# A change to a kernel

A Trainium2 kernel in raw Bass. Each change is traced through the code before it is run; then its result is given, and at the end why.

## The inputs

From the reference program:

~~~python
kernel_name = 'mk_adaln_d1_jaxref_r2_9c056e'
~~~

The reference program's inputs, by name, type and shape:

~~~text
L0_attn_x: float32 [8, 1024, 512]
L0_attn_wq: float32 [4, 512, 128]
L0_attn_wk: float32 [4, 512, 128]
L0_attn_wv: float32 [4, 512, 128]
L0_attn_wo: float32 [512, 512]
L0_ffn_W1: float32 [512, 2048]
L0_ffn_b1: float32 [2048]
L0_ffn_W2: float32 [2048, 512]
L0_ffn_b2: float32 [512]
L0_c: float32 [8, 512]
L0_wmod: float32 [512, 3072]
~~~

## The kernel

This version passes the check below. Parts that the changes do not touch are left out, as marked.

~~~python
from contextlib import ExitStack
import numpy as np
import concourse.bass as bass
from concourse import mybir
F32 = mybir.dt.float32
F32R = mybir.dt.float32r
BF16 = mybir.dt.bfloat16
ALU = mybir.AluOpType
ACT = mybir.ActivationFunctionType
AX = mybir.AxisListType
P = 128
B, T, D = 8, 1024, 512
H, DH = 4, 128
INTER = 2048
KB = D // P
NT = T // P
IB = INTER // P
ROT = DH // 2
HALF = ROT // 2
QKV = 3 * DH
EPS = 1e-5
GATE_MIN = 0.25
MASKED = -1e30
STEPS = H * NT
CHUNKS = NT + NT // 2
GT = 4
GROUPS = NT // GT
SA, CA, GA, SB, CB, GB, B2G = range(7)
WO_STEP = [1, 2, 4, 5, 7, 8, 10, 11]
LN_STEP = [17, 19, 21, 23, 25, 26, 28, 30]
TAIL_STEPS = 14
# ... lines 32 to 36 left out
def p_column(i):
    return P * (i * (i + 1) // 2)
def chunks_of(i):
    return [2 * i, 2 * i + 1] if i < NT // 2 else [NT // 2 + i]
class Step:
    def __init__(self, b, k, kind):
        self.b, self.k, self.kind = b, k, kind
        self.h, self.i = divmod(k, NT)
        self.n = b * STEPS + k
        self.scores = kind != "tail"
        self.project = self.has_project(k)
        self.natural = (kind not in ("first", "tail")) if k == 0 else self.has_project(k - 1)
        self.turn = kind != "tail" if k < 2 else self.has_project(k - 2)
        self.out = [j for j, s in enumerate(WO_STEP) if s == k] if kind != "first" else []
    def has_project(self, k):
        return self.kind in ("first", "middle") or (self.kind == "last" and k < STEPS - NT)
    def has_chunk(self, s):
        if s < NT:
            return not (self.kind == "first" and self.h == 0 or self.kind == "tail" and self.h > 0)
        return self.kind != "tail"
    def chunk_count(self, s):
        return self.b * (H * CHUNKS) + self.h * CHUNKS + s + 1 - NT
    def chunk(self, s):
        if s < 0:
            return 0, GT - 1, (self.h + 1) % 2
        if s < NT:
            return 1, s, (self.h + 1) % 2
        return 0, s - NT, self.h % 2
    def w1_pieces(self, schedule):
        before = 0 if self.kind == "last" else len(schedule["last"])
        return [before + m for m, k in enumerate(schedule.get(self.kind, [])) if k == self.k]
    def ln(self, step):
        known = self.kind in ("first", "middle") and self.k - step in LN_STEP
        return LN_STEP.index(self.k - step) if known else None
def batch_rows(engine, body):
    body(0, "first", STEPS)
    with engine.Fori(1, B - 1) as b:
        body(b, "middle", STEPS)
    body(B - 1, "last", STEPS)
    body(B, "tail", TAIL_STEPS)
def wait_alone(engine, semaphore, value, passed, at_least):
    value = value if isinstance(value, int) else engine.to_reg(value)
    engine.wait_ge(passed, at_least)
    engine.wait_ge(semaphore, value)
def prepare(nc, t, mod_table, w):
    with ExitStack() as ctx:
        def sb(name, shape, dt=F32):
            return ctx.enter_context(nc.sbuf_tensor(name, shape, dt))
        def sem(name):
            return ctx.enter_context(nc.semaphore(name))
        stage = sb("weight_stage", [P, 3, KB, H, DH])
        wmod = sb("wmod_stage", [P, KB, 6 * D])
        mask = sb("mask", [P, P])
        c_cols = sb("c_cols", [P, KB, B])
        e_cols = sb("e_cols", [P, KB, B])
        d_cols = sb("d_cols", [P, KB, B])
        r_cols = sb("r_cols", [P, KB, B])
        silu = sb("silu", [P, KB, B])
        rows = sb("mod_rows", [B, 7, D])
        b2_rows = sb("b2_rows", [B, D])
        mag = sb("gate_magnitude", [B, 2, D])
        sign = sb("gate_sign", [B, 2, D])
        acc = [ctx.enter_context(nc.psum_tensor(f"mod_acc{r}", [P, D], F32)) for r in range(6)]
        c_in = sem("c_loaded")
        const_in = sem("tables_loaded")
        wmod_in = [sem(f"wmod{k}_loaded") for k in range(KB)]
        stage_in = [sem(f"stage{j}_loaded") for j in range(3)]
        hi_made = sem("weight_hi_made")
        exp_done = sem("exp_done")
        chain = sem("vector_chain")
        silu_done = sem("silu_done")
        acc_done = sem("mod_rows_multiplied")
        shifts_done = sem("shift_rows_done")
        rows_done = sem("mod_rows_done")
        stored = sem("mod_rows_stored")
        finish = [GA, GB, CA, CB, SA, SB]
        block = ctx.enter_context(nc.Block())
        def parts(j, kb):
            cols = slice(j * DH, (j + 1) * DH)
            return w["wqkv_hi"][:, kb, :, cols], w["wqkv_lo"][:, kb, :, cols], 1.0 / DH if j == 0 else 1.0
        @block.sync
        def _(sp):
            for kb in range(KB):
                sp.dma_start(c_cols[:, kb, :], t["c"][:, kb * P:(kb + 1) * P].rearrange("b p -> p b"),
                             allow_slow_non_contiguous=True).then_inc(c_in, 16)
            for k in range(KB):
                sp.dma_start(wmod[:, k, :], t["wmod"][k * P:(k + 1) * P, :]).then_inc(wmod_in[k], 16)
            sp.dma_start(b2_rows[:], t["b2"].rearrange("(a d) -> a d", a=1).to_broadcast([B, D])).then_inc(const_in, 16)
            sp.dma_start(w["ident"][:], t["ident"]).then_inc(const_in, 16)
            sp.dma_start(mask[:], t["mask"]).then_inc(const_in, 16)
            for j, name in enumerate(("wq", "wk", "wv")):
                for kb in range(KB):
                    sp.dma_start(stage[:, j, kb, :, :],
                                 t[name][:, kb * P:(kb + 1) * P, :].rearrange("h p k -> p h k")).then_inc(stage_in[j], 16)
            sp.dma_start(w["cos"][:], t["cos"]).then_inc(const_in, 16)
            sp.dma_start(w["sin"][:], t["sin"]).then_inc(const_in, 16)
            sp.wait_ge(shifts_done, 2)
            sp.wait_ge(rows_done, 1)
            sp.dma_start(mod_table, rows[:]).then_inc(stored, 16)
            sp.wait_ge(const_in, 16 * 5)
            sp.wait_ge(stored, 16)
        @block.scalar
        def _(act):
            def weights_high(j):
                act.wait_ge(stage_in[j], 16 * KB)
                for kb in range(KB):
                    hi, _, factor = parts(j, kb)
                    act.activation(hi, stage[:, j, kb, :, :], ACT.Copy, scale=factor).then_inc(hi_made, 1)
            act.wait_ge(c_in, 16 * KB)
            act.activation(e_cols[:], c_cols[:], ACT.Exp, scale=-1.0).then_inc(exp_done, 1)
            weights_high(0)
            weights_high(1)
            for r in (SA, SB):
                act.wait_ge(acc_done, finish.index(r) + 1)
                act.activation(rows[:, r, :], acc[r][0:B, :], ACT.Copy).then_inc(shifts_done, 1)
            weights_high(2)
        @block.vector
        def _(dve):
            n = [0]
            def link(ins):
                n[0] += 1
                ins.then_inc(chain, 1)
                dve.wait_ge(chain, n[0])
            def weights_low(j):
                for kb in range(KB):
                    hi, lo, factor = parts(j, kb)
                    dve.wait_ge(hi_made, j * KB + kb + 1)
                    dve.scalar_tensor_tensor(out=lo, in0=stage[:, j, kb, :, :], scalar=factor,
                                             in1=hi.bitcast(F32), op0=ALU.mult, op1=ALU.subtract)
            dve.wait_ge(exp_done, 1)
            link(dve.tensor_scalar(d_cols[:], e_cols[:], 1.0, None, ALU.add))
            link(dve.reciprocal(r_cols[:], d_cols[:]))
            dve.tensor_tensor(silu[:], c_cols[:], r_cols[:], ALU.mult).then_inc(silu_done, 1)
            weights_low(0)
            weights_low(1)
            for j, r in enumerate((GA, GB)):
                dve.wait_ge(acc_done, finish.index(r) + 1)
                dve.tensor_scalar(mag[:, j, :], acc[r][0:B, :], -1.0, None, ALU.mult)
                link(dve.tensor_scalar(sign[:, j, :], acc[r][0:B, :], 0.0, 2.0, ALU.is_ge, ALU.mult))
                link(dve.tensor_tensor(mag[:, j, :], acc[r][0:B, :], mag[:, j, :], ALU.max))
                link(dve.tensor_scalar(mag[:, j, :], mag[:, j, :], GATE_MIN, None, ALU.max))
                link(dve.scalar_tensor_tensor(out=rows[:, r, :], in0=sign[:, j, :], scalar=-1.0,
                                              in1=mag[:, j, :], op0=ALU.add, op1=ALU.mult))
            for r in (CA, CB):
                dve.wait_ge(acc_done, finish.index(r) + 1)
                dve.tensor_scalar(rows[:, r, :], acc[r][0:B, :], 1.0, None, ALU.add)
            dve.wait_ge(const_in, 16 * 5)
            dve.tensor_tensor(rows[:, B2G, :], rows[:, GB, :], b2_rows[:], ALU.mult).then_inc(rows_done, 1)
            dve.tensor_copy(w["ident16"][:], w["ident"][:])
            dve.tensor_copy(w["mask16"][:], mask[:])
            weights_low(2)
        @block.tensor
        def _(pe):
            pe.wait_ge(silu_done, 1)
            for k in range(KB):
                pe.wait_ge(wmod_in[k], 16)
                for r in finish:
                    ins = pe.matmul(acc[r][0:B, :], silu[:, k, :], wmod[:, k, r * D:(r + 1) * D],
                                    start=(k == 0), stop=(k == KB - 1))
                    if k == KB - 1:
                        ins.then_inc(acc_done, 1)
def attention(nc, t, mod_table, x1, w, w1):
    x_tiles = t["x"].rearrange("b (i p) d -> b i p d", p=P)
    x1_tiles = x1.rearrange("b (i p) d -> b i p d", p=P)
    with ExitStack() as ctx:
        def sb(name, shape, dt=F32):
            return ctx.enter_context(nc.sbuf_tensor(name, shape, dt))
        def psum(name, shape):
            return ctx.enter_context(nc.psum_tensor(name, shape, F32))
        def sem(name):
            return ctx.enter_context(nc.semaphore(name))
        def pair(name, shape):
            return sb(name + "_hi", shape, F32R), sb(name + "_lo", shape, F32R)
        wqkv_hi, wqkv_lo, wo_hi, wo_lo = w["wqkv_hi"], w["wqkv_lo"], w["wo_hi"], w["wo_lo"]
        ident = w["ident"]
        hT_hi, hT_lo = w["hT_hi"], w["hT_lo"]
        qT_hi, qT_lo = pair("qT", [P, T])
# ... lines 214 to 288 left out
        def ln_tile(b, i):
            if isinstance(b, int) and b == 0:
                return probs[:, i * D:(i + 1) * D]
            return x_ln[:, i % 2, :]
        wo_stage = oT[:, :, 0:D]
        def w1_piece(matrix, m):
            kb, c = divmod(m * W1_PIECE, INTER)
            return matrix[:, kb, c:c + W1_PIECE]
        block = ctx.enter_context(nc.Block())
        @block.sync
        def _(sp):
            def load_w1(m):
                if m == 0:
                    sp.wait_ge(qkv_done, B * STEPS)
                if m >= W1_STAGES:
                    sp.wait_ge(w1_lo_made, m - W1_STAGES + 1)
                kb, c = divmod(m * W1_PIECE, INTER)
                sp.dma_start(w1["stage"][:, m % W1_STAGES, :],
                             t["W1"][kb * P:(kb + 1) * P, c:c + W1_PIECE]).then_inc(w1_in[m % W1_STAGES], 16)
            def load_ln(b, i):
                sp.wait_ge(ln_turned, b * NT + i - 1)
                sp.dma_start(x_ln[:, i % 2, :], x_tiles[b, i]).then_inc(x_ln_in[i % 2], 16)
            def load_ln_rows(b):
                if not (isinstance(b, int) and b == 0):
                    sp.wait_ge(normed, b * NT)
                sp.dma_start(row_ca[:], mod_table[b, CA, :].partition_broadcast(P)).then_inc(ln_rows_in, 16)
                sp.dma_start(row_sa[:], mod_table[b, SA, :].partition_broadcast(P)).then_inc(ln_rows_in, 16)
            def load_ga(b):
                if not (isinstance(b, int) and b == 0):
                    sp.wait_ge(gated_done, b * NT)
                sp.dma_start(row_ga[:], mod_table[b, GA, :].partition_broadcast(P)).then_inc(ga_in, 16)
            def load_res(b, i):
                if not (isinstance(b, int) and b == 0 and i < 2):
                    sp.wait_ge(x1_out[i % 2], b * (NT // 2 * 16) + i // 2 * 16)
                sp.dma_start(x_res[:, i % 2, :], x_tiles[b, i]).then_inc(x_res_in[i % 2], 16)
            def store(b, i):
                wait_alone(sp, x1_done, b * NT + i + 1, ga_in, 16)
                sp.dma_start(x1_tiles[b, i], x_res[:, i % 2, :]).then_inc(x1_out[i % 2], 16)
            for i in range(NT):
                if i == 2:
                    load_ln_rows(0)
                sp.dma_start(ln_tile(0, i), x_tiles[0, i]).then_inc(x_first_in[i], 16)
            for kb in range(KB):
                sp.dma_start(wo_stage[:, kb, :], t["wo"][kb * P:(kb + 1) * P, :]).then_inc(wo_in, 16)
            def body(b, kind, steps):
                for k in range(steps):
                    st = Step(b, k, kind)
                    if k == 1 and kind in ("first", "middle"):
                        load_ln_rows(b + 1)
                    for j in [j for j, s in enumerate(WO_STEP) if kind != "first" and s + 1 == k]:
                        store(b - 1, j)
                        if j + 2 < NT:
                            load_res(b - 1, j + 2)
                    if k == WO_STEP[-1] + 2 and kind != "tail":
                        load_ga(b)
                        load_res(b, 0)
                        load_res(b, 1)
                    t_ln = st.ln(-3)
                    if t_ln is not None:
                        load_ln(b + 1, t_ln)
                    for m in st.w1_pieces(W1_LOAD):
                        load_w1(m)
            batch_rows(sp, body)
            for j in range(2):
                sp.wait_ge(x1_out[j], 16 * B * NT // 2)
        @block.tensor
        def _(pe):
            def three(out, a_hi, a_lo, b_hi, b_lo, start, stop):
                pe.matmul(out, a_hi, b_hi, start=start, stop=False)
                pe.matmul(out, a_hi, b_lo, start=False, stop=False)
                return pe.matmul(out, a_lo, b_hi, start=False, stop=stop)
# ... lines 360 to 370 left out
            def turn(n, i):
                pe.wait_ge(rotated, n + 1)
                if not (isinstance(n, int) and n == 0):
                    pe.wait_ge(qk_lo_done, n)
                pe.transpose(turn_ps[:, 0:P], nat[:, i % 2, 0:DH], ident[:])
                pe.transpose(turn_ps[:, P:2 * P], nat[:, i % 2, DH:2 * DH], ident[:]).then_inc(turned, 1)
            def scores(st):
                i, par = st.i, st.h % 2
# ... lines 379 to 443 left out
            def body(b, kind, steps):
                for k in range(steps):
                    st = Step(b, k, kind)
                    i = st.i
                    nb, nh = (b + 1, 0) if st.h == H - 1 else (b, st.h + 1)
                    if kind == "tail" and k >= NT:
                        for j in st.out:
                            output(b - 1, j)
                        continue
                    if st.scores:
                        scores(st)
                    todo = chunks_of(i)
                    slot(st, todo[0])
                    if st.ln(0) is not None:
                        turn_ln(b + 1, st.ln(0))
                    if st.project:
                        project(nb, nh, i, range(0, KB // 2))
                    if st.turn:
                        turn(st.n + NT - 2, (i - 2) % NT)
                    if len(todo) > 1:
                        slot(st, todo[1])
                    if st.project:
                        project(nb, nh, i, range(KB // 2, KB))
                    for j in st.out:
                        output(b - 1, j)
            batch_rows(pe, body)
        @block.scalar
        def _(act):
            def natural(n, i):
                act.wait_ge(qkv_done, n + 1)
                if not (isinstance(n, int) and n < 2):
                    act.wait_ge(turned, n - 1)
                    act.wait_ge(v_lo_done, n - 1)
                act.activation(nat[:, i % 2, :], qkv_ps[:, 0:QKV], ACT.Copy).then_inc(nat_copied, 1)
            def v_high(n, i, par):
                act.wait_ge(nat_copied, n + 1)
                act.activation(v_hi[:, par, i, :], nat[:, i % 2, 2 * DH:QKV], ACT.Copy).then_inc(v_hi_done, 1)
            def oT_tile_hi_of(b, i):
                act.wait_ge(oT_done, b * (2 * H) + 2 * H - 1 + i // GT)
                if not (isinstance(b, int) and b == 0 and i == 0):
                    act.wait_ge(y_done, b * NT + i)
                act.activation(oT_tile_hi[:], oT[:, :, i * P:(i + 1) * P], ACT.Copy).then_inc(oT_hi_done, 1)
            def qk_hi(n, i, par):
                act.wait_ge(turned, n + 1)
                cols = slice(i * P, (i + 1) * P)
                act.activation(qT_hi[:, cols], turn_ps[:, 0:P], ACT.Copy)
                act.activation(kT_hi[:, par, cols], turn_ps[:, P:2 * P], ACT.Copy).then_inc(qk_hi_done, 1)
            def hT_hi_of(b, i):
                act.wait_ge(ln_turned, b * NT + i + 1)
                act.activation(hT_hi[:, :, i * P:(i + 1) * P], mix_ps[:].rearrange("p (k c) -> p k c", k=KB),
                               ACT.Copy).then_inc(hT_hi_done, 1)
            def w1_high(m):
                act.wait_ge(w1_in[m % W1_STAGES], 16 * (m // W1_STAGES + 1))
                act.activation(w1_piece(w1["hi"], m), w1["stage"][:, m % W1_STAGES, :],
                               ACT.Copy).then_inc(w1_hi_made, 1)
            def pT_hi_of(st, s):
                if s < CHUNKS and st.has_chunk(s):
                    group, j, _ = st.chunk(s)
                    c0 = max(0, j - GT * group) * P
                    act.wait_ge(pT_done, st.chunk_count(s))
                    act.activation(pT_hi[:, s % 2, c0:], pT_ps[s % 2][:, c0:], ACT.Copy).then_inc(pT_hi_done, 1)
            def attended(st, s):
                if st.has_chunk(s - 1):
                    group, _, _ = st.chunk(s - 1)
                    act.wait_ge(pv_done, st.chunk_count(s - 1))
                    head = (st.h - 1) % H
                    if st.kind == "first" and st.h == 0:
                        act.wait_ge(wo_lo_made, 1)
                    if head == 0 and not (st.kind == "first"):
                        act.wait_ge(oT_lo_done, (st.b - 1) * NT + (group + 1) * GT)
                    act.activation(oT[:, head, group * GT * P:(group + 1) * GT * P], o_ps[:],
                                   ACT.Copy).then_inc(oT_done, 1)
            def exps(st):
                i = st.i
                W = (i + 1) * P
                act.wait_ge(max_done, st.n + 1)
                act.activation(probs[:, p_column(i):p_column(i) + W], s_ps[:, 0:W], ACT.Exp,
                               bias=neg_max[:, i:i + 1], accum_out=row_sum[:, i:i + 1]).then_inc(exp_done, 1)
            for i in range(NT):
                hT_hi_of(0, i)
                if i > 0:
                    natural(i - 1, i - 1)
                    v_high(i - 1, i - 1, 0)
                if i > 1:
                    qk_hi(i - 2, i - 2, 0)
            natural(NT - 1, NT - 1)
            v_high(NT - 1, NT - 1, 0)
            act.wait_ge(wo_in, 16 * KB)
            act.activation(wo_hi[:], wo_stage, ACT.Copy).then_inc(wo_hi_made, 1)
            def body(b, kind, steps):
                for k in range(steps):
                    st = Step(b, k, kind)
                    i = st.i
                    todo = chunks_of(i)
                    if st.natural:
                        natural(st.n + NT - 1, (i - 1) % NT)
                    if kind == "tail" and k > NT // 2:
                        for j in st.out:
                            oT_tile_hi_of(b - 1, j)
                        for m in st.w1_pieces(W1_SPLIT):
                            w1_high(m)
                        continue
                    for j in st.out:
                        oT_tile_hi_of(b - 1, j)
                    pT_hi_of(st, todo[0])
                    if i == 0:
                        attended(st, 0)
                    if i == NT // 2:
                        attended(st, NT)
                    if st.natural:
                        v_high(st.n + NT - 1, (i - 1) % NT, (st.h + (i > 0)) % 2)
                    if st.ln(0) is not None:
                        hT_hi_of(b + 1, st.ln(0))
                    if st.scores:
                        exps(st)
                    if st.turn:
                        qk_hi(st.n + NT - 2, (i - 2) % NT, (st.h + (i > 1)) % 2)
                    if len(todo) > 1:
                        pT_hi_of(st, todo[1])
                    for m in st.w1_pieces(W1_SPLIT):
                        w1_high(m)
            batch_rows(act, body)
        @block.vector
        def _(dve):
            def ropes(n, i):
                dve.wait_ge(nat_copied, n + 1)
                if not (isinstance(n, int) and n == 0):
                    dve.wait_ge(rotated, n)
                qk = nat[:, i % 2, 0:2 * DH].rearrange("p (t c) -> p t c", t=2)
                even, odd = slice(0, HALF), slice(HALF, ROT)
                def table(name, part):
                    return w[name][:, i:i + 1, part].to_broadcast([P, 2, part.stop - part.start])
                dve.tensor_tensor(by_cos[:], qk[:, :, 0:ROT], table("cos", slice(0, ROT)), ALU.mult)
                dve.tensor_tensor(by_sin[:, :, even], qk[:, :, odd], table("sin", even), ALU.mult)
                dve.tensor_tensor(by_sin[:, :, odd], qk[:, :, even], table("sin", odd), ALU.mult).then_inc(ropes_done, 1)
            def rotate(n, i):
                dve.wait_ge(ropes_done, n + 1)
                qk = nat[:, i % 2, 0:2 * DH].rearrange("p (t c) -> p t c", t=2)
                dve.tensor_tensor(qk[:, :, 0:ROT], by_cos[:], by_sin[:], ALU.add).then_inc(rotated, 1)
            def v_low(n, i, par):
                dve.wait_ge(v_hi_done, n + 1)
                dve.tensor_tensor(v_lo[:, par, i, :], nat[:, i % 2, 2 * DH:QKV], v_hi[:, par, i, :].bitcast(F32),
                                  ALU.subtract).then_inc(v_lo_done, 1)
            def qk_lo(n, i, par):
                dve.wait_ge(qk_hi_done, n + 1)
                cols = slice(i * P, (i + 1) * P)
                dve.tensor_tensor(qT_lo[:, cols], turn_ps[:, 0:P], qT_hi[:, cols].bitcast(F32), ALU.subtract)
                dve.tensor_tensor(kT_lo[:, par, cols], turn_ps[:, P:2 * P], kT_hi[:, par, cols].bitcast(F32),
                                  ALU.subtract).then_inc(qk_lo_done, 1)
            def hT_lo_of(b, i):
                dve.wait_ge(hT_hi_done, b * NT + i + 1)
                dve.tensor_tensor(hT_lo[:, :, i * P:(i + 1) * P], mix_ps[:].rearrange("p (k c) -> p k c", k=KB),
                                  hT_hi[:, :, i * P:(i + 1) * P].bitcast(F32), ALU.subtract).then_inc(hT_lo_done, 1)
            def pT_lo_of(st, s):
                if s < CHUNKS and st.has_chunk(s):
                    group, j, _ = st.chunk(s)
                    c0 = max(0, j - GT * group) * P
                    dve.wait_ge(pT_hi_done, st.chunk_count(s))
                    dve.tensor_tensor(pT_lo[:, s % 2, c0:], pT_ps[s % 2][:, c0:], pT_hi[:, s % 2, c0:].bitcast(F32),
                                      ALU.subtract).then_inc(pT_lo_done, 1)
            def maxima(st):
                i = st.i
                dve.wait_ge(scores_done, st.n + 1)
                dve.tensor_reduce(neg_max[:, i:i + 1], s_ps[:, 0:(i + 1) * P], AX.X, ALU.max,
                                  negate=True).then_inc(max_done, 1)
            def inverse(st):
                dve.wait_ge(exp_done, st.n + 1)
                dve.reciprocal(inv_sum[:, st.i:st.i + 1], row_sum[:, st.i:st.i + 1]).then_inc(inv_done, 1)
            def normalise(st):
                i = st.i
                dve.wait_ge(inv_done, st.n + 1)
                p = probs[:, p_column(i):p_column(i + 1)]
                dve.tensor_scalar(p, p, inv_sum[:, i:i + 1], None, ALU.mult).then_inc(last_probs_done, 1)
            def ln_stats(b, i):
                if isinstance(b, int) and b == 0:
                    dve.wait_ge(x_first_in[i], 16)
                else:
                    dve.wait_ge(x_ln_in[i % 2], (b - 1) * (NT // 2 * 16) + (i // 2 + 1) * 16)
                dve.bn_stats(stats[:, i % 2, :], ln_tile(b, i)).then_inc(bn_done, 1)
                wait_alone(dve, bn_done, b * NT + i + 1, bn_done, 1)
                dve.bn_aggr(mean_var[:, i % 2, :], stats[:, i % 2, :]).then_inc(mv_done, 1)
            def ln_apply(b, i):
                x = ln_tile(b, i)
                if i == 0:
                    dve.wait_ge(ln_rows_in, b * 32 + 32)
                dve.wait_ge(mv_done, b * NT + i + 1)
                dve.scalar_tensor_tensor(out=x, in0=x, scalar=mean_var[:, i % 2, 0:1], in1=row_ca[:],
                                         op0=ALU.subtract, op1=ALU.mult).then_inc(scaled, 1)
                dve.wait_ge(scaled, b * NT + i + 1)
                dve.wait_ge(rstd_done, b * NT + i + 1)
                dve.scalar_tensor_tensor(out=x, in0=x, scalar=rstd[:, i % 2, :], in1=row_sa[:],
                                         op0=ALU.mult, op1=ALU.add).then_inc(normed, 1)
            def oT_tile_lo_of(b, i):
                dve.wait_ge(oT_hi_done, b * NT + i + 1)
                dve.tensor_tensor(oT_tile_lo[:], oT[:, :, i * P:(i + 1) * P], oT_tile_hi[:].bitcast(F32),
                                  ALU.subtract).then_inc(oT_lo_done, 1)
            def gate(b, i):
                dve.wait_ge(y_done, b * NT + i + 1)
                if i == 0:
                    dve.wait_ge(ga_in, b * 16 + 16)
                if not (isinstance(b, int) and b == 0 and i == 0):
                    dve.wait_ge(x1_done, b * NT + i)
                dve.tensor_tensor(gated[:], mix_ps[:], row_ga[:], ALU.mult).then_inc(gated_done, 1)
            ln_stats(0, 0)
            for i in range(NT + 2):
                if i + 1 < NT:
                    ln_stats(0, i + 1)
                if i < NT:
                    ln_apply(0, i)
                if i > 1:
                    ropes(i - 2, i - 2)
                    v_low(i - 2, i - 2, 0)
                    rotate(i - 2, i - 2)
                if i < NT:
                    hT_lo_of(0, i)
                if 2 < i <= NT:
                    qk_lo(i - 3, i - 3, 0)
            def body(b, kind, steps):
                for k in range(steps):
                    st = Step(b, k, kind)
                    i = st.i
                    todo = chunks_of(i)
                    if kind != "first":
                        for j in [j for j, s in enumerate(WO_STEP) if s + 1 == k]:
                            gate(b - 1, j)
                    if st.scores:
                        maxima(st)
                    if not (kind == "tail" and k > NT // 2):
                        pT_lo_of(st, todo[0])
                    for j in st.out:
                        oT_tile_lo_of(b - 1, j)
                    if st.natural:
                        ropes(st.n + NT - 1, (i - 1) % NT)
                        v_low(st.n + NT - 1, (i - 1) % NT, (st.h + (i > 0)) % 2)
                        rotate(st.n + NT - 1, (i - 1) % NT)
                    if st.scores:
                        inverse(st)
                        if i % GT == GT - 1:
                            normalise(st)
                    if st.ln(0) is not None:
                        hT_lo_of(b + 1, st.ln(0))
                    if st.turn:
                        qk_lo(st.n + NT - 2, (i - 2) % NT, (st.h + (i > 1)) % 2)
                    if len(todo) > 1 and not (kind == "tail" and k > NT // 2):
                        pT_lo_of(st, todo[1])
                    if st.ln(-1) is not None:
                        ln_apply(b + 1, st.ln(-1))
                    if st.ln(-2) is not None:
                        ln_stats(b + 1, st.ln(-2))
            batch_rows(dve, body)
        @block.gpsimd
        def _(pool):
            pool.memset(minus_half[:], -0.5).then_inc(half_set, 1)
            pool.wait_ge(half_set, 1)
            def normalise(st):
                i = st.i
                wait_alone(pool, inv_done, st.n + 1, half_set, 1)
                p = probs[:, p_column(i):p_column(i + 1)]
                pool.tensor_scalar(p, p, inv_sum[:, i:i + 1], None, ALU.mult).then_inc(probs_done, 1)
            def inverse_deviation(b, i):
                wait_alone(pool, mv_done, b * NT + i + 1, half_set, 1)
                pool.tensor_scalar(rstd[:, i % 2, :], mean_var[:, i % 2, 1:2], EPS, None, ALU.add).then_inc(eps_done, 1)
                pool.wait_ge(eps_done, b * NT + i + 1)
                pool.tensor_tensor(rstd[:, i % 2, :], rstd[:, i % 2, :], minus_half[:], ALU.pow).then_inc(rstd_done, 1)
            def residual(b, i):
                pool.wait_ge(gated_done, b * NT + i + 1)
                pool.wait_ge(x_res_in[i % 2], b * (NT // 2 * 16) + (i // 2 + 1) * 16)
                x = x_res[:, i % 2, :]
                pool.tensor_tensor(x, x, gated[:], ALU.add).then_inc(x1_done, 1)
            def w1_low(m):
                pool.wait_ge(w1_hi_made, m + 1)
                pool.tensor_tensor(w1_piece(w1["lo"], m), w1["stage"][:, m % W1_STAGES, :],
                                   w1_piece(w1["hi"], m).bitcast(F32), ALU.subtract).then_inc(w1_lo_made, 1)
            for i in range(NT):
                inverse_deviation(0, i)
            pool.wait_ge(wo_hi_made, 1)
            pool.tensor_tensor(wo_lo[:], wo_stage, wo_hi[:].bitcast(F32), ALU.subtract).then_inc(wo_lo_made, 1)
            def body(b, kind, steps):
                for k in range(steps):
                    st = Step(b, k, kind)
                    i = st.i
                    if kind != "first":
                        for j in [j for j, s in enumerate(WO_STEP) if s + 1 == k]:
                            residual(b - 1, j)
                    if st.scores and i % GT < GT - 1:
                        normalise(st)
                    t_ln = st.ln(-2)
                    if t_ln is not None:
                        inverse_deviation(b + 1, t_ln)
                    for m in st.w1_pieces(W1_SPLIT):
                        w1_low(m)
            batch_rows(pool, body)
def ffn(nc, t, mod_table, x1, out, w1, hT_hi, ident):
    x1_groups = x1.rearrange("b (g i p) d -> b g p i d", p=P, i=GT)
    out_groups = out.rearrange("b (g i p) d -> b g p i d", p=P, i=GT)
    N = GT * P
    LN_SLOT = [7, 9, 11, 13]
    with ExitStack() as ctx:
        def sb(name, shape, dt=F32):
            return ctx.enter_context(nc.sbuf_tensor(name, shape, dt))
        def psum(name):
            return ctx.enter_context(nc.psum_tensor(name, [P, 512], F32))
        def sem(name):
            return ctx.enter_context(nc.semaphore(name))
# ... lines 748 to 769 left out
        const_in = sem("ffn_tables_loaded")
# ... lines 771 to 795 left out
        PIECE = GT // 2
        PIECES = IB // PIECE
        W2_SPLIT = [[2], [3], [4, 5], [6, 7]]
        w2_blocks = t["W2"].rearrange("(q i p) d -> q p i d", p=P, i=PIECE)
        def stage(m):
            return x[:, 1, m % 2 * PIECE:(m % 2 + 1) * PIECE, :]
        block = ctx.enter_context(nc.Block())
        def groups(engine, body):
            body(0, 0, "first")
            body(0, 1, "middle")
            with engine.Fori(1, B - 1) as b:
                body(b, 0, "middle")
                body(b, 1, "middle")
            body(B - 1, 0, "middle")
            body(B - 1, 1, "last")
        def after(b, g):
            return (b, 1) if g == 0 else (b + 1, 0)
        def tiles(b, g):
            return b * (GROUPS * GT) + g * GT
        @block.sync
        def _(sp):
            def load_group(b, g):
                if not (isinstance(b, int) and b == 0):
                    sp.wait_ge(out_done[g], b * 16)
                sp.dma_start(x[:, g, :, :], x1_groups[b, g]).then_inc(x_in[g], 16)
            def load_ln_rows(b):
                if not (isinstance(b, int) and b == 0):
                    sp.wait_ge(normed, b * (GROUPS * GT))
                    sp.wait_ge(biased, b * (GROUPS * GT))
                for r, row in ((CB, row_cb), (SB, row_sb), (B2G, row_b2g)):
                    sp.dma_start(row[:], mod_table[b, r, :].partition_broadcast(P)).then_inc(ln_rows_in, 16)
            def load_gb(b):
                if not (isinstance(b, int) and b == 0):
                    sp.wait_ge(z_out, b * (GROUPS * GT))
                sp.dma_start(row_gb[:], mod_table[b, GB, :].partition_broadcast(P)).then_inc(gb_in, 16)
            def store(b, g):
                wait_alone(sp, summed, tiles(b, g) + GT, gb_in, 16)
                sp.dma_start(out_groups[b, g], x[:, g, :, :]).then_inc(out_done[g], 16)
            load_group(0, 0)
            load_ln_rows(0)
            sp.dma_start(b1_cols[:], t["b1"].rearrange("(i p) -> p i", p=P),
                         allow_slow_non_contiguous=True).then_inc(const_in, 16)
            for m in range(PIECES):
                if m >= 2:
                    sp.wait_ge(w2_made, m - 1)
                sp.dma_start(stage(m), w2_blocks[m]).then_inc(w2_in[m % 2], 16)
            load_gb(0)
            sp.wait_ge(w2_made, PIECES)
            load_group(0, 1)
            def body(b, g, kind):
                if kind != "first":
                    pb, pg = (b, 0) if g == 1 else (b - 1, 1)
                    store(pb, pg)
                    if g == 0:
                        load_gb(b)
                        load_group(b, 1)
                    elif not (isinstance(b, int) and b == B - 1):
                        load_group(b + 1, 0)
                if g == 0 and not (isinstance(b, int) and b == B - 1):
                    load_ln_rows(b + 1)
            groups(sp, body)
            store(B - 1, 1)
            for j in range(2):
                sp.wait_ge(out_done[j], 16 * B)
        @block.tensor
        def _(pe):
            def three(out_ps, a_hi, a_lo, b_hi, b_lo, start, stop):
                pe.matmul(out_ps, a_hi, b_hi, start=start, stop=False)
                pe.matmul(out_ps, a_hi, b_lo, start=False, stop=False)
                return pe.matmul(out_ps, a_lo, b_hi, start=False, stop=stop)
            def turn(b, g, j):
                n = tiles(b, g) + j
                pe.wait_ge(normed, n + 1)
                if not (isinstance(n, int) and n == 0):
                    pe.wait_ge(hT_lo_done, n)
                for kb in range(KB):
                    ins = pe.transpose(ln_ps[:, kb * P:(kb + 1) * P], xn[:, j % 2, kb * P:(kb + 1) * P], ident[:])
                ins.then_inc(ln_turned, 1)
            def up(b, g, i):
                n = b * (GROUPS * IB) + g * IB + i
                if i == 0:
                    pe.wait_ge(hT_lo_done, tiles(b, g) + GT)
                if not (isinstance(n, int) and n < 2):
                    pe.wait_ge(relu_done, n - 1)
                for kb in range(KB):
                    ins = three(a_ps[i % 2][:], w1_hi[:, kb, i * P:(i + 1) * P], w1_lo[:, kb, i * P:(i + 1) * P],
                                hT_hi[:, g, kb, :], hT_lo[:, g, kb, :], kb == 0, kb == KB - 1)
                ins.then_inc(a_done, 1)
            def down(b, g, i):
                n = b * (GROUPS * IB) + g * IB + i
                pe.wait_ge(a_lo_done, n + 1)
                for j in range(GT):
                    if i == 0 and not (isinstance(b, int) and b == 0 and g == 0):
                        pe.wait_ge(z_out, tiles(b, g) - GT + j + 1)
                    cols = slice(j * P, (j + 1) * P)
                    ins = three(z_ps[j][:], aT_hi[:, i % 2, cols], aT_lo[:, i % 2, cols],
                                w2_hi[:, i, :], w2_lo[:, i, :], i == 0, i == IB - 1)
                    if i == IB - 1:
                        ins.then_inc(z_done, 1)
                if i < IB - 1:
                    ins.then_inc(up_used, 1)
            for j in range(GT):
                turn(0, 0, j)
            def body(b, g, kind):
                for i in range(IB):
                    up(b, g, i)
                    if i > 0:
                        if kind == "first":
                            pe.wait_ge(w2_made, (i - 1) // PIECE + 1)
                        down(b, g, i - 1)
                    elif kind != "first":
                        pb, pg = (b, 0) if g == 1 else (b - 1, 1)
                        down(pb, pg, IB - 1)
                    if i in LN_SLOT and kind != "last":
                        turn(*after(b, g), LN_SLOT.index(i))
            groups(pe, body)
            down(B - 1, 1, IB - 1)
        @block.scalar
        def _(act):
            def hT_hi_of(b, g, j):
                act.wait_ge(ln_turned, tiles(b, g) + j + 1)
                act.activation(hT_hi[:, g, :, j * P:(j + 1) * P], ln_ps[:].rearrange("p (k c) -> p k c", k=KB),
                               ACT.Copy).then_inc(hT_hi_done, 1)
            def activate(b, g, i):
                n = b * (GROUPS * IB) + g * IB + i
                act.wait_ge(a_done, n + 1)
                if not (isinstance(n, int) and n < 2):
                    act.wait_ge(a_lo_done, n - 1)
                act.activation(relu[:, i % 2, :], a_ps[i % 2][:], ACT.Relu, bias=b1_cols[:, i:i + 1])
                act.activation(aT_hi[:, i % 2, :], a_ps[i % 2][:], ACT.Relu,
                               bias=b1_cols[:, i:i + 1]).then_inc(relu_done, 1)
            def w2_high(m):
                act.wait_ge(w2_in[m % 2], 16 * (m // 2 + 1))
                act.activation(w2_hi[:, m * PIECE:(m + 1) * PIECE, :], stage(m), ACT.Copy).then_inc(w2_hi_made, 1)
            for j in range(GT):
                hT_hi_of(0, 0, j)
            for m in range(2):
                w2_high(m)
            act.wait_ge(const_in, 16)
            def body(b, g, kind):
                for i in range(IB):
                    activate(b, g, i)
                    if kind == "first" and i < len(W2_SPLIT):
                        for m in W2_SPLIT[i]:
                            w2_high(m)
                    if i in LN_SLOT and kind != "last":
                        hT_hi_of(*after(b, g), LN_SLOT.index(i))
            groups(act, body)
        @block.vector
        def _(dve):
            def w2_low(m):
                blocks = slice(m * PIECE, (m + 1) * PIECE)
                dve.wait_ge(w2_hi_made, m + 1)
                dve.tensor_tensor(w2_lo[:, blocks, :], stage(m), w2_hi[:, blocks, :].bitcast(F32),
                                  ALU.subtract).then_inc(w2_made, 1)
            def ln_stats(b, g, j):
                n = tiles(b, g) + j
                if j == 0:
                    dve.wait_ge(x_in[g], b * 16 + 16)
                dve.bn_stats(stats[:, j % 2, :], x[:, g, j, :]).then_inc(bn_done, 1)
                wait_alone(dve, bn_done, n + 1, bn_done, 1)
                dve.bn_aggr(mean_var[:, j % 2, :], stats[:, j % 2, :]).then_inc(mv_done, 1)
            def ln_apply(b, g, j):
                n = tiles(b, g) + j
                if j == 0 and g == 0:
                    dve.wait_ge(ln_rows_in, b * 48 + 48)
                dve.wait_ge(mv_done, n + 1)
                if not (isinstance(n, int) and n < 2):
                    dve.wait_ge(ln_turned, n - 1)
                dve.scalar_tensor_tensor(out=xn[:, j % 2, :], in0=x[:, g, j, :], scalar=mean_var[:, j % 2, 0:1],
                                         in1=row_cb[:], op0=ALU.subtract, op1=ALU.mult).then_inc(scaled, 1)
                dve.wait_ge(scaled, n + 1)
                dve.wait_ge(rstd_done, n + 1)
                dve.scalar_tensor_tensor(out=xn[:, j % 2, :], in0=xn[:, j % 2, :], scalar=rstd[:, j % 2, :],
                                         in1=row_sb[:], op0=ALU.mult, op1=ALU.add).then_inc(normed, 1)
            def hT_lo_of(b, g, j):
                cols = slice(j * P, (j + 1) * P)
                dve.wait_ge(hT_hi_done, tiles(b, g) + j + 1)
                dve.tensor_tensor(hT_lo[:, g, :, cols], ln_ps[:].rearrange("p (k c) -> p k c", k=KB),
                                  hT_hi[:, g, :, cols].bitcast(F32), ALU.subtract).then_inc(hT_lo_done, 1)
            def a_low(b, g, i):
                n = b * (GROUPS * IB) + g * IB + i
                dve.wait_ge(relu_done, n + 1)
                dve.tensor_tensor(aT_lo[:, i % 2, :], relu[:, i % 2, :], aT_hi[:, i % 2, :].bitcast(F32),
                                  ALU.subtract).then_inc(a_lo_done, 1)
            def gate(b, g, j):
                n = tiles(b, g) + j
                dve.wait_ge(z_done, n + 1)
                if j == 0 and g == 0:
                    dve.wait_ge(gb_in, b * 16 + 16)
                if not (isinstance(n, int) and n < 2):
                    dve.wait_ge(summed, n - 1)
                dve.tensor_tensor(gated[:, j % 2, :], z_ps[j][:], row_gb[:], ALU.mult).then_inc(z_out, 1)
            ln_stats(0, 0, 0)
            for j in range(GT):
# ... lines 991 to 996 left out
            def body(b, g, kind):
                for i in range(IB):
                    a_low(b, g, i)
                    if kind == "first" and i < len(W2_SPLIT):
                        for m in W2_SPLIT[i]:
                            w2_low(m)
                    if i == 0 and kind != "first":
                        pb, pg = (b, 0) if g == 1 else (b - 1, 1)
                        for j in range(GT):
                            gate(pb, pg, j)
                    if kind != "last":
                        if i + 2 in LN_SLOT:
                            ln_stats(*after(b, g), LN_SLOT.index(i + 2))
                        if i + 1 in LN_SLOT:
                            ln_apply(*after(b, g), LN_SLOT.index(i + 1))
                        if i in LN_SLOT:
                            hT_lo_of(*after(b, g), LN_SLOT.index(i))
# ... lines 1014 to 1017 left out
        def _(pool):
            pool.memset(minus_half[:], -0.5).then_inc(half_set, 1)
            pool.wait_ge(half_set, 1)
            def inverse_deviation(b, g, j):
                n = tiles(b, g) + j
                wait_alone(pool, mv_done, n + 1, half_set, 1)
                pool.tensor_scalar(rstd[:, j % 2, :], mean_var[:, j % 2, 1:2], EPS, None, ALU.add).then_inc(eps_done, 1)
                pool.wait_ge(eps_done, n + 1)
                pool.tensor_tensor(rstd[:, j % 2, :], rstd[:, j % 2, :], minus_half[:], ALU.pow).then_inc(rstd_done, 1)
            def bias(b, g, j):
                pool.wait_ge(normed, tiles(b, g) + j + 1)
                pool.tensor_tensor(x[:, g, j, :], x[:, g, j, :], row_b2g[:], ALU.add).then_inc(biased, 1)
            def residual(b, g, j):
                n = tiles(b, g) + j
                pool.wait_ge(z_out, n + 1)
                pool.wait_ge(biased, n + 1)
                pool.tensor_tensor(x[:, g, j, :], x[:, g, j, :], gated[:, j % 2, :], ALU.add).then_inc(summed, 1)
            for j in range(GT):
                inverse_deviation(0, 0, j)
                bias(0, 0, j)
            def body(b, g, kind):
                if kind != "first":
                    pb, pg = (b, 0) if g == 1 else (b - 1, 1)
                    for j in range(GT):
                        residual(pb, pg, j)
                if kind != "last":
                    for j in range(GT):
                        inverse_deviation(*after(b, g), j)
                        bias(*after(b, g), j)
            groups(pool, body)
            for j in range(GT):
                residual(B - 1, 1, j)
def build(nc, t, out):
    mod_table = nc.dram_tensor("mod_table", [B, 7, D], F32, kind="Internal").ap()
    x1 = nc.dram_tensor("x1", [B, T, D], F32, kind="Internal").ap()
    with ExitStack() as outer:
        word, qkv_size, hT_size, w1_size = 4, KB * H * QKV, KB * T, KB * INTER
        start = (nc.sbuf_base + 31) // 32 * 32
        outer.enter_context(nc.sbuf_tensor("region", [P, 2 * qkv_size + 2 * hT_size], F32))
        ident = outer.enter_context(nc.sbuf_tensor("ident", [P, P], F32))
        behind_w1 = 2 * w1_size
        assert behind_w1 == 2 * qkv_size + hT_size
        def placed(name, at, shape, dt=F32R):
            return nc.alloc_sbuf_tensor_at(name, shape, dt, offset=start + word * at)
# ... lines 1062 to 1066 left out
        with ExitStack() as ctx:
            def sb(name, shape, dt=F32):
                return ctx.enter_context(nc.sbuf_tensor(name, shape, dt))
# ... lines 1070 to 1075 left out
                "cos": sb("cos", [P, NT, ROT]), "sin": sb("sin", [P, NT, ROT]), "ident": ident,
                "ident16": sb("ident16", [P, P], BF16), "mask16": sb("mask16", [P, P], BF16),
# ... lines 1078 to 1082 left out
def tables():
    freqs = np.power(np.float32(10000.0), -np.arange(HALF, dtype=np.float32) / np.float32(HALF)).astype(np.float32)
    radians = np.arange(T, dtype=np.float32)[:, None] * freqs[None, :]
    cos, sin = np.cos(radians).astype(np.float32), np.sin(radians).astype(np.float32)
    by_tile = lambda a: np.ascontiguousarray(a.reshape(NT, P, ROT).transpose(1, 0, 2))
    upper = np.triu(np.ones((P, P), np.float32), 1)
    return {
        "cos": by_tile(np.concatenate([cos, cos], 1)), "sin": by_tile(np.concatenate([-sin, sin], 1)), "ident": np.eye(P, dtype=np.float32),
        "mask": upper * np.float32(MASKED),
    }
_NAMES = {"L0_attn_x": "x", "L0_attn_wq": "wq", "L0_attn_wk": "wk", "L0_attn_wv": "wv", "L0_attn_wo": "wo",
          "L0_ffn_W1": "W1", "L0_ffn_b1": "b1", "L0_ffn_W2": "W2", "L0_ffn_b2": "b2", "L0_c": "c", "L0_wmod": "wmod"}
def kernel(**inputs):
# ... lines 1096 to 1100 left out
    for short, a in {**named, **tables()}.items():
        arrays[f"in_{short}"] = a
        t[short] = nc.dram_tensor(f"in_{short}", a.shape, mybir.dt.from_np(a.dtype), kind="ExternalInput").ap()
    out = nc.dram_tensor("out", (B, T, D), F32, kind="ExternalOutput").ap()
# ... lines 1105 to 1108 left out
~~~

## The check

Each version is built for the chip and then run in the instruction-level simulator with its race detector on. The run must end, and the outputs must be finite and agree with the reference within bounds. A version can fail by a data race, a semaphore race, a deadlock, NaN or inf, wrong values, a read of memory that it has not written, or a refusal by the build. The simulator fills memory that was never written with NaN and refuses most reads of bytes that still belong to an earlier tile. The race detector takes semaphore waits and drains, with what follows from them, as order. Queue order serves between TensorE's matmuls and transposes, except in the row-tile case below; on another engine it does not order a compute instruction's write after an earlier compute instruction's read, whatever the distance. It also counts as data races, when nothing orders them, two engines on one PSUM bank and 32-partition quadrant, reads included; two matmuls from different row tiles of one tiling mode into one bank and quadrant; and two Pool instructions in which different Q7 cores both read or both write the same 16 partitions, the cores being counted from each operand's start partition. A wait on an engine's compute instruction covers its earlier compute instructions. Most reads of SBUF or PSUM bytes last written under another tensor's name are refused, padding included.

## Change 1, to the kernel above

~~~diff
--- before.py
+++ after.py
@@ -98,7 +98,8 @@
         sign = sb("gate_sign", [B, 2, D])
         acc = [ctx.enter_context(nc.psum_tensor(f"mod_acc{r}", [P, D], F32)) for r in range(6)]
         c_in = sem("c_loaded")
-        const_in = sem("tables_loaded")
+        small_in = sem("ident_mask_b2_loaded")
+        tables_in = sem("rope_tables_loaded")
         wmod_in = [sem(f"wmod{k}_loaded") for k in range(KB)]
         stage_in = [sem(f"stage{j}_loaded") for j in range(3)]
         hi_made = sem("weight_hi_made")
@@ -106,7 +107,8 @@
         chain = sem("vector_chain")
         silu_done = sem("silu_done")
         acc_done = sem("mod_rows_multiplied")
-        shifts_done = sem("shift_rows_done")
+        magnitude_done = sem("gate_magnitude_done")
+        plain_done = sem("shift_scale_rows_done")
         rows_done = sem("mod_rows_done")
         stored = sem("mod_rows_stored")
         finish = [GA, GB, CA, CB, SA, SB]
@@ -121,19 +123,19 @@
                              allow_slow_non_contiguous=True).then_inc(c_in, 16)
             for k in range(KB):
                 sp.dma_start(wmod[:, k, :], t["wmod"][k * P:(k + 1) * P, :]).then_inc(wmod_in[k], 16)
-            sp.dma_start(b2_rows[:], t["b2"].rearrange("(a d) -> a d", a=1).to_broadcast([B, D])).then_inc(const_in, 16)
-            sp.dma_start(w["ident"][:], t["ident"]).then_inc(const_in, 16)
-            sp.dma_start(mask[:], t["mask"]).then_inc(const_in, 16)
+            sp.dma_start(b2_rows[:], t["b2"].rearrange("(a d) -> a d", a=1).to_broadcast([B, D])).then_inc(small_in, 16)
+            sp.dma_start(w["ident"][:], t["ident"]).then_inc(small_in, 16)
+            sp.dma_start(mask[:], t["mask"]).then_inc(small_in, 16)
             for j, name in enumerate(("wq", "wk", "wv")):
                 for kb in range(KB):
                     sp.dma_start(stage[:, j, kb, :, :],
                                  t[name][:, kb * P:(kb + 1) * P, :].rearrange("h p k -> p h k")).then_inc(stage_in[j], 16)
-            sp.dma_start(w["cos"][:], t["cos"]).then_inc(const_in, 16)
-            sp.dma_start(w["sin"][:], t["sin"]).then_inc(const_in, 16)
-            sp.wait_ge(shifts_done, 2)
+            sp.dma_start(w["cos"][:], t["cos"]).then_inc(tables_in, 16)
+            sp.dma_start(w["sin"][:], t["sin"]).then_inc(tables_in, 16)
+            sp.wait_ge(plain_done, 4)
             sp.wait_ge(rows_done, 1)
             sp.dma_start(mod_table, rows[:]).then_inc(stored, 16)
-            sp.wait_ge(const_in, 16 * 5)
+            sp.wait_ge(tables_in, 32)
             sp.wait_ge(stored, 16)
         @block.scalar
         def _(act):
@@ -146,9 +148,13 @@
             act.activation(e_cols[:], c_cols[:], ACT.Exp, scale=-1.0).then_inc(exp_done, 1)
             weights_high(0)
             weights_high(1)
-            for r in (SA, SB):
+            for j, r in enumerate((GA, GB)):
                 act.wait_ge(acc_done, finish.index(r) + 1)
-                act.activation(rows[:, r, :], acc[r][0:B, :], ACT.Copy).then_inc(shifts_done, 1)
+                act.activation(mag[:, j, :], acc[r][0:B, :], ACT.Abs).then_inc(magnitude_done, 1)
+            for r in (CA, CB, SA, SB):
+                act.wait_ge(acc_done, finish.index(r) + 1)
+                act.activation(rows[:, r, :], acc[r][0:B, :], ACT.Identity,
+                               bias=1.0 if r in (CA, CB) else 0.0).then_inc(plain_done, 1)
             weights_high(2)
         @block.vector
         def _(dve):
@@ -168,22 +174,18 @@
             link(dve.reciprocal(r_cols[:], d_cols[:]))
             dve.tensor_tensor(silu[:], c_cols[:], r_cols[:], ALU.mult).then_inc(silu_done, 1)
             weights_low(0)
+            dve.wait_ge(small_in, 16 * 3)
+            dve.tensor_copy(w["ident16"][:], w["ident"][:])
+            dve.tensor_copy(w["mask16"][:], mask[:])
             weights_low(1)
             for j, r in enumerate((GA, GB)):
                 dve.wait_ge(acc_done, finish.index(r) + 1)
-                dve.tensor_scalar(mag[:, j, :], acc[r][0:B, :], -1.0, None, ALU.mult)
-                link(dve.tensor_scalar(sign[:, j, :], acc[r][0:B, :], 0.0, 2.0, ALU.is_ge, ALU.mult))
-                link(dve.tensor_tensor(mag[:, j, :], acc[r][0:B, :], mag[:, j, :], ALU.max))
+                dve.tensor_scalar(sign[:, j, :], acc[r][0:B, :], 0.0, 2.0, ALU.is_ge, ALU.mult)
+                dve.wait_ge(magnitude_done, j + 1)
                 link(dve.tensor_scalar(mag[:, j, :], mag[:, j, :], GATE_MIN, None, ALU.max))
                 link(dve.scalar_tensor_tensor(out=rows[:, r, :], in0=sign[:, j, :], scalar=-1.0,
                                               in1=mag[:, j, :], op0=ALU.add, op1=ALU.mult))
-            for r in (CA, CB):
-                dve.wait_ge(acc_done, finish.index(r) + 1)
-                dve.tensor_scalar(rows[:, r, :], acc[r][0:B, :], 1.0, None, ALU.add)
-            dve.wait_ge(const_in, 16 * 5)
             dve.tensor_tensor(rows[:, B2G, :], rows[:, GB, :], b2_rows[:], ALU.mult).then_inc(rows_done, 1)
-            dve.tensor_copy(w["ident16"][:], w["ident"][:])
-            dve.tensor_copy(w["mask16"][:], mask[:])
             weights_low(2)
         @block.tensor
         def _(pe):
@@ -507,7 +509,7 @@
                     group, _, _ = st.chunk(s - 1)
                     act.wait_ge(pv_done, st.chunk_count(s - 1))
                     head = (st.h - 1) % H
-                    if st.kind == "first" and st.h == 0:
+                    if st.kind == "first" and head == 0:
                         act.wait_ge(wo_lo_made, 1)
                     if head == 0 and not (st.kind == "first"):
                         act.wait_ge(oT_lo_done, (st.b - 1) * NT + (group + 1) * GT)
@@ -645,17 +647,19 @@
                     dve.wait_ge(x1_done, b * NT + i)
                 dve.tensor_tensor(gated[:], mix_ps[:], row_ga[:], ALU.mult).then_inc(gated_done, 1)
             ln_stats(0, 0)
+            ln_stats(0, 1)
+            ln_apply(0, 0)
             for i in range(NT + 2):
+                if i + 2 < NT:
+                    ln_stats(0, i + 2)
                 if i + 1 < NT:
-                    ln_stats(0, i + 1)
+                    ln_apply(0, i + 1)
                 if i < NT:
-                    ln_apply(0, i)
+                    hT_lo_of(0, i)
                 if i > 1:
                     ropes(i - 2, i - 2)
                     v_low(i - 2, i - 2, 0)
                     rotate(i - 2, i - 2)
-                if i < NT:
-                    hT_lo_of(0, i)
                 if 2 < i <= NT:
                     qk_lo(i - 3, i - 3, 0)
             def body(b, kind, steps):
~~~

### Trace

1. The hunks in order.
- H1: `const_in` in `prepare` is split into `small_in` and `tables_in`.
- H2: `shifts_done` is replaced by `magnitude_done` and `plain_done`.
- H3: SP loads of `b2_rows`, `ident`, `mask` increment `small_in`; `cos`, `sin` increment `tables_in`; the `mod_table` store waits `plain_done` 4.
- H4: ScalarE gains `Abs` from `acc[GA]`, `acc[GB]` into `mag`, and writes `rows` CA, CB, SA, SB with `Identity`.
- H5: VectorE moves the `ident16`/`mask16` copies up, loses the two magnitude instructions, the `link` on `sign`, the CA/CB loop and the `const_in` wait; it waits `magnitude_done`.
- H6: `attended` waits `wo_lo_made` on `head == 0` instead of `st.h == 0`.
- H7: VectorE prologue of `attention` runs `ln_stats` two tiles ahead, `ln_apply` one ahead; touches slots `i % 2` of `stats`, `mean_var`, `rstd`.

2. H1 to H3, counts. `small_in` gets three DMAs, 48; the wait is `16 * 3`. `tables_in` gets two, 32; the wait is 32. Both are full totals, so no mix of partial increments meets them. `plain_done` gets four increments and is waited at 4. SP no longer waits for the three small loads itself, but `rows_done` comes from VectorE after `dve.wait_ge(small_in, 16 * 3)`, which also covers the read of `b2_rows`. The store of `rows[:]` needs seven rows: CA, CB, SA, SB through `plain_done`; GA, GB, B2G through `rows_done`, the last VectorE write. Closed.

3. H4, legality and first writers. ScalarE reads fp32 PSUM, partitions 0 to 7, and writes fp32 SBUF. The Trainium skill, ScalarE: Activation LUTs, lists abs and identity as fillers in every table set, and allows an immediate bias. `mag[:, j, :]` is now first written by `Abs` and read by VectorE after `dve.wait_ge(magnitude_done, j + 1)`. Values: |acc| equals max(acc, -acc), and acc + 1.0 equals the old add. Whether the builder takes `bias=1.0` as written cannot be told from the printed lines; no finding rests on it.

4. H4 against H5, the banks of the gate rows. Each `acc[r]` is `[P, D]` fp32, 512 × 4 = 2048 bytes a partition, one bank. `finish = [GA, GB, CA, CB, SA, SB]`, so `acc_done` reaches 1 for GA and 2 for GB.
- j = 0, ScalarE: `act.wait_ge(acc_done, 1)`, then `act.activation(mag[:, 0, :], acc[GA][0:B, :], ACT.Abs)`.
- j = 0, VectorE: `dve.wait_ge(acc_done, 1)`, then `dve.tensor_scalar(sign[:, 0, :], acc[GA][0:B, :], ...)`, and only afterwards `dve.wait_ge(magnitude_done, 1)`.
Both read the same bank, quadrant 0. Is either read ordered before the other?

5. VectorE after ScalarE? Before the `sign` instruction VectorE has waited `exp_done` 1 and, in `weights_low(1)`, `hi_made` up to 1·4 + 3 + 1 = 8. Increment 8 is the last copy of `weights_high(1)`, which stands before both `Abs` instructions in ScalarE's stream. A wait covers earlier instructions only, so the `Abs` is outside it. The `magnitude_done` wait comes one line after the read. `acc_done` descends from `silu_done` and the `wmod` loads, not from `Abs`.

6. ScalarE after VectorE? Its waits are `c_in`, `stage_in[0]`, `stage_in[1]` and `acc_done`. The only VectorE instruction reachable through them is the `silu` product, far ahead of the `sign` read. No order exists either way. For j = 1, VectorE has waited `magnitude_done` 1, which covers the GA `Abs` only, so the two reads of `acc[GB]` are unordered as well. The Trainium skill, PSUM — Partial Sum Buffer, states that two engines on one bank and quadrant collide even when both only read, and the check counts that pair as a data race. In the passing version each bank had a single reader: GA, GB, CA, CB on VectorE, SA, SB on ScalarE. The fault follows from the waits alone and holds on every schedule.

7. H5, the rest. `sign` lost its `link`; the next linked `tensor_scalar` on `mag` covers it before `scalar_tensor_tensor` reads `sign`. `chain` counts stay consistent through `n[0]`. `rows[:, GB, :]` is linked before the B2G product. CA, CB, SA, SB banks are now read by ScalarE alone, each after its `acc_done` count 3 to 6, while TensorE writes later banks only. No cycle arises: `Abs` waits on TensorE, which waits on `silu_done`, issued before any new wait. `ident16` and `mask16` are written after the loads have landed.

8. H6. In kind "first", `st.h == 0`: at i = 0 `attended(st, 0)` tests `has_chunk(-1)`, false; at i = 4 it tests `has_chunk(7)`, false. So the old wait was never emitted and `oT` is first written at `st.h == 1`, where `head` = 0, for group 0 at columns 0:512, the bytes of `wo_stage`. The new condition places the wait there. `wo_lo_made` is incremented by Pool after eight `inverse_deviation` calls and `wo_hi_made`, all before the bodies, so the wait is met and only adds order.

9. H7, order on VectorE: stats 0, stats 1, apply 0; i = 0: stats 2, apply 1, `hT_lo_of` 0; i = 5: stats 7, apply 6, `hT_lo_of` 5; i = 6: apply 7; i = 7: `hT_lo_of` 7; i = 9: ropes 7. Each count stays 8 and in tile order, and `qk_lo` still runs 0 to 5.

10. H7, slot reuse. `ln_stats(0, 2)` writes `stats` slot 0, last read by `bn_aggr` 0, which `dve.wait_ge(mv_done, 1)` in apply 0 covers. It writes `mean_var` slot 0, read by apply 0's first instruction, covered by `scaled` 1, and by Pool, covered by `rstd_done` 1. Pool's `inverse_deviation(0, 2)` writes `rstd` slot 0, read by apply 0's second instruction. Pool waits `mv_done` 3, from `bn_aggr` 2, issued after that read, and a wait covers earlier instructions. The sequence stats, apply of each slot is the same at i = 5. No race appears.

11. H7, cycles. `hT_lo_of(0, i)` now precedes `ropes(i - 2)`. It needs `hT_hi_done` i + 1; ScalarE reaches `hT_hi_of(0, i)` after `natural(i - 2)` and `qk_hi(i - 3)`, which need `turned` i − 2, hence `rotated` i − 2 from VectorE trip i − 1, and `qk_lo_done` i − 3, also trip i − 1. Both are earlier. TensorE's prologue, `turn_ln` and `project` are left out, so this is traced no further.

12. Weighing. The unordered reads of `acc[GA]` by ScalarE's `Abs` and VectorE's `sign` instruction lie in `prepare`, ahead of anything in `attention`, and are certain on every schedule; `acc[GB]` repeats them. The other hunks close on printed lines or come later. The forecast is a data race in the form of a PSUM bank conflict.

Verdict before the run: it fails with a data race (chance of passing: 4 in 100).

### Result

The version failed with a data race.

~~~text
PsumBankConflict: PSUM bank conflict (core 0): DVE READ(mod_acc2) and the earlier Activation READ(mod_acc2) both use PSUM bank 2, partitions 0-31, and nothing orders them: the earlier instruction is Activation instruction #10 and engine DVE is only synchronized with Activation instructions through #9.
Prior Instruction I-104 : ACT Activation wait:S[mod_rows_multiplied]>=1 out=[dt.float32@gate_magnitude_set:[[1024, 8], [1, 512]]] in=[dt.float32@mod_acc2_set:[[512, 8], [1, 512]], 0, 1, 0] func=ActivationFunctionType.Abs  update:S[gate_magnitude_done]++1
Current Instruction I-148 : DVE TensorScalarPtr wait:S[mod_rows_multiplied]>=1 out=[dt.float32@gate_sign_set:[[1024, 8], [1, 512]]] in=[dt.float32@mod_acc2_set:[[512, 8], [1, 512]], 0, 2] op0=AluOpType.is_ge reverse0=False op1=AluOpType.mult reverse1=False apply_transpose=False is_tensor_scalar_addr=False is_scalar_tensor_tensor=False is_tensor_tensor_scan=False negate_second_output=False 
~~~

## Trying a fix

Steps 4 to 6 already found this: `mod_acc2` is `acc[GA]`, instruction #10 is the `Abs`, and VectorE reads while synchronized only through #9. The repair must place `magnitude_done` before the `sign` read; with `j + 1` that also orders `acc[GB]`.

~~~diff
--- before.py
+++ after.py
@@ -181,6 +181,6 @@
             for j, r in enumerate((GA, GB)):
                 dve.wait_ge(acc_done, finish.index(r) + 1)
+                dve.wait_ge(magnitude_done, j + 1)
                 dve.tensor_scalar(sign[:, j, :], acc[r][0:B, :], 0.0, 2.0, ALU.is_ge, ALU.mult)
-                dve.wait_ge(magnitude_done, j + 1)
                 link(dve.tensor_scalar(mag[:, j, :], mag[:, j, :], GATE_MIN, None, ALU.max))
                 link(dve.scalar_tensor_tensor(out=rows[:, r, :], in0=sign[:, j, :], scalar=-1.0,
~~~

Each `sign` read now follows the `Abs` on its bank. The wait only moves up one line, and `Abs` needs nothing from VectorE beyond the silu product, so no cycle arises and no count changes. The linked `mag` instruction still covers `sign` before its use. The remaining risk is a fault hidden so far, above all a cycle between the reordered VectorE prologue in `attention` and the left-out TensorE prologue; the printed waits show none. Chance of passing: 84 in 100.

The patched version passed the check.

The run confirms the order on both gate banks; the patched version was not run on a chip. The patch cures the fault: each `sign` read follows its `Abs`. It gives up only the overlap of those two reads of one bank, which was the fault, and keeps every hunk. The reordered `attention` prologue passed as part of the whole; no run tested that hunk alone.

## Why change 1 failed

The rule: two engines may not use one PSUM bank and 32-partition quadrant unordered, even when both only read. The check counts such a pair, and the Trainium skill, PSUM — Partial Sum Buffer, agrees. Before the change VectorE alone read the gate banks, and its order after the matmul was enough.

A chip would be harmed when the two reads overlap in time: that page reports status 1004 and mostly wrong data for colliding readers.

The trace in hindsight. Steps 4 to 6 decided it, with the right pair.

Step 6 says "The only VectorE instruction reachable through them is the `silu` product"; `silu_done` covers three: the `d_cols` add, the reciprocal and that product. All three precede the `sign` read, so the finding and the patch stand.

The second fault, on `acc[GB]`, goes unreported; the patched version mends it through `magnitude_done` 2 at j = 1. The `acc_done` wait kept there is now redundant, since `Abs` waits for the same count.

Step 3's doubt is settled: `bias=1.0` builds. Step 11 stopped at left-out TensorE lines; the patched version keeps the reordered prologue and ends in the simulator.

To carry over. When part of the evacuation of a PSUM tile moves to a second engine, list every reader of that bank and quadrant and check that waits, direct or through other engines, order any two reads by different engines. A shared wait on the matmul's semaphore orders neither against the other.
